# A change to a kernel

A Trainium2 kernel in Tile for eight cores. Each change is traced through the code before it is run; then its result is given, and at the end why.

## The reference

~~~python
import numpy as np
import jax
import jax.numpy as jnp
def _softmax(x, axis=-1):
    return jax.nn.softmax(x, axis=axis)
def _gelu(x):
    return jax.nn.gelu(x, approximate=True)
def _silu(x):
    return jax.nn.silu(x)
def _sigmoid(x):
    return jax.nn.sigmoid(x)
def _layernorm(x, axis=-1, eps=1e-05):
    m = jnp.mean(x, axis=axis, keepdims=True)
    v = jnp.var(x, axis=axis, keepdims=True)
    return (x - m) / jnp.sqrt(v + eps)
def _scatter_add(tgt, idx, src, axis=0):
    return tgt.at[idx].add(src)
def _segment_sum(src, seg, n):
    return jax.ops.segment_sum(src, seg, n)
kernel_name = 'mk_adj_resnorm_d1_adj_r2_546442'
def setup_float32(seed: int=0):
    np.random.seed(seed)
    _w = jnp.asarray
    def _rec_inputs():
        import jax
        import jax.numpy as jnp
        _gk = jax.random.key(0)
        x = 7.22e-05 + 1 * jax.random.normal(jax.random.fold_in(_gk, 1), (16, 512, 256), jnp.float32)
        _w = (1.0 + jnp.arange(512, dtype=jnp.float32)) ** (-0.5)
        _w = _w / _w.mean()
        _pij = jnp.clip(0.0078125 * _w[:, None] * _w[None, :], 0.0, 1.0)
        _a = jax.random.uniform(jax.random.fold_in(_gk, 2), (512, 512)) < _pij
        _a = jnp.logical_or(_a, jnp.swapaxes(_a, -1, -2))
        _a = jnp.logical_or(_a, jnp.eye(512, dtype=bool))
        _af = _a.astype(jnp.float32)
        _af = _af * jax.random.uniform(jax.random.fold_in(_gk, 3), (512, 512), jnp.float32, 0.05, 0.00390622)
        adj = _af
        return (x, adj)
    x, adj = _rec_inputs()
    def _L0_gnn_setup():
        import jax, jax.numpy as jnp
        import numpy as np
        B, N, D, T = (64, 128, 256, 3)
        def _lin(v, W, b):
            return jnp.einsum('...i,oi->...o', v, W) + b
        key = jax.random.key(0)
        ks = jax.random.split(key, 12)
        s2 = 1.0 / np.sqrt(2 * D)
        s1 = 1.0 / np.sqrt(D)
        return {'x': jax.random.normal(ks[0], (B, N, D), jnp.float32), 'in_mat': jax.random.uniform(ks[1], (N, N), jnp.float32) / N, 'out_mat': jax.random.uniform(ks[2], (N, N), jnp.float32) / N, 'w3_w': jax.random.normal(ks[3], (D, 2 * D), jnp.float32) * s2, 'w3_b': jnp.zeros((D,), jnp.float32), 'u3_w': jax.random.normal(ks[4], (D, D), jnp.float32) * s1, 'u3_b': jnp.zeros((D,), jnp.float32), 'w4_w': jax.random.normal(ks[5], (D, 2 * D), jnp.float32) * s2, 'w4_b': jnp.zeros((D,), jnp.float32), 'w5_w': jax.random.normal(ks[6], (D, 2 * D), jnp.float32) * s2, 'w5_b': jnp.zeros((D,), jnp.float32), 'u5_w': jax.random.normal(ks[7], (D, D), jnp.float32) * s1, 'u5_b': jnp.zeros((D,), jnp.float32)}
    _L0_gnn_all = _L0_gnn_setup()
    _L0_gnn_in = {k: v for k, v in _L0_gnn_all.items() if k in ('w3_w', 'w3_b', 'u3_w', 'u3_b', 'w4_w', 'w4_b', 'w5_w', 'w5_b', 'u5_w', 'u5_b')}
    del _L0_gnn_all
    return {'x': x, 'adj': adj, 'L0_gnn_w3_w': _L0_gnn_in['w3_w'], 'L0_gnn_w3_b': _L0_gnn_in['w3_b'], 'L0_gnn_u3_w': _L0_gnn_in['u3_w'], 'L0_gnn_u3_b': _L0_gnn_in['u3_b'], 'L0_gnn_w4_w': _L0_gnn_in['w4_w'], 'L0_gnn_w4_b': _L0_gnn_in['w4_b'], 'L0_gnn_w5_w': _L0_gnn_in['w5_w'], 'L0_gnn_w5_b': _L0_gnn_in['w5_b'], 'L0_gnn_u5_w': _L0_gnn_in['u5_w'], 'L0_gnn_u5_b': _L0_gnn_in['u5_b']}
def reference_float32(x, adj, L0_gnn_w3_w, L0_gnn_w3_b, L0_gnn_u3_w, L0_gnn_u3_b, L0_gnn_w4_w, L0_gnn_w4_b, L0_gnn_w5_w, L0_gnn_w5_b, L0_gnn_u5_w, L0_gnn_u5_b):
    import jax
    import jax.numpy as jnp
    def _L0_gnn_ref(x, in_mat, out_mat, w3_w, w3_b, u3_w, u3_b, w4_w, w4_b, w5_w, w5_b, u5_w, u5_b):
        import jax, jax.numpy as jnp
        import numpy as np
        B, N, D, T = (64, 128, 256, 3)
        def _lin(v, W, b):
            return jnp.einsum('...i,oi->...o', v, W) + b
        h = x
        for _ in range(T):
            a_in = jnp.einsum('nm,bmd->bnd', in_mat, h)
            a_out = jnp.einsum('nm,bmd->bnd', out_mat, h)
            av = jnp.concatenate([a_in, a_out], axis=-1)
            z = jax.nn.sigmoid(_lin(av, w3_w, w3_b) + _lin(h, u3_w, u3_b))
            r = jax.nn.sigmoid(_lin(av, w4_w, w4_b) + _lin(h, u3_w, u3_b))
            hv = jnp.tanh(_lin(av, w5_w, w5_b) + _lin(r * h, u5_w, u5_b))
            h = (1.0 - z) * h + z * hv
        return h
    x = _layernorm(x + _L0_gnn_ref(x, adj, adj, L0_gnn_w3_w, L0_gnn_w3_b, L0_gnn_u3_w, L0_gnn_u3_b, L0_gnn_w4_w, L0_gnn_w4_b, L0_gnn_w5_w, L0_gnn_w5_b, L0_gnn_u5_w, L0_gnn_u5_b), axis=-1)
    return x
_drawn_inputs = setup_float32
def setup_float32(seed=0):
    import zlib
    import numpy as np
    out = dict(_drawn_inputs(seed))
    spreads = {'L0_gnn_w3_b': (0.0, 0.46),
     'L0_gnn_u3_b': (0.0, 0.406),
     'L0_gnn_w4_b': (0.0, 0.8),
     'L0_gnn_w5_b': (0.0, 0.1),
     'L0_gnn_u5_b': (0.0, 0.1)}
    factors = {'L0_gnn_w3_w': 2.889, 'L0_gnn_w4_w': 7.03}
    for name, (base, spread) in spreads.items():
        noise = np.random.default_rng([zlib.crc32(name.encode()), seed]).standard_normal(out[name].shape)
        drawn = base * np.exp(spread * noise) if base else spread * noise
        out[name] = jnp.asarray(drawn.astype(out[name].dtype))
    for name, factor in factors.items():
        out[name] = (out[name] * factor).astype(out[name].dtype)
    return out
def setup_inputs():
    return {k: jnp.asarray(v).astype(jnp.bfloat16) for k, v in setup_float32(0).items()}
def reference(**inputs):
    out = reference_float32(**{k: v.astype(jnp.float32) for k, v in inputs.items()})
    return jax.tree.map(lambda v: v.astype(jnp.bfloat16), out)
~~~

## The kernel

This version passes the check below.

~~~python
from concourse import bass, mybir
from concourse.masks import make_identity
from concourse.replica_groups import get_cc_xor_peer_info
BF = mybir.dt.bfloat16
F32 = mybir.dt.float32
I32 = mybir.dt.int32
ACT = mybir.ActivationFunctionType
ALU = mybir.AluOpType
EPS = 1e-5
T = 3
GROUPS = [list(range(8))]
PIECES = [(b, t) for b in range(2) for t in range(4)]
NEAR_FAR = (2, 4, 5, 6, 7)
ARRIVALS = [(ci, lo, hi) for ci in range(8) for lo, hi in ([(1, 3), (4, 7)] if ci in NEAR_FAR else [(1, 7)])]
def input_shard_spec():
    return {"x": (("core_a", "core_b", "hbm"), None, None)}
def kernel(tc, ins, outs):
    nc = tc.nc
    out = outs[0]
    x, adj = ins["x"], ins["adj"]
    with (
        tc.sbuf_pool(name="c", bufs=1) as c,
        tc.sbuf_pool(name="w", bufs=2) as w,
        tc.sbuf_pool(name="s", bufs=4) as s,
        tc.psum_pool(name="pa", bufs=2) as pa,
        tc.psum_pool(name="pr", bufs=2) as pr,
        tc.psum_pool(name="pv", bufs=2) as pv,
        tc.psum_pool(name="pt", bufs=2) as pt,
        tc.manual_schedule(engines={mybir.EngineType.PE, mybir.EngineType.DVE, mybir.EngineType.Activation, mybir.EngineType.Pool}),
    ):
        xt = [c.tile([128, 4, 256], BF, name=f"x{b}") for b in range(2)]
        xv = [x[b].rearrange("(t p) d -> p t d", t=4) for b in range(2)]
        adj_sb = c.tile([128, 4, 512], BF, name="adj_sb")
        adjv = adj.rearrange("(t p) m -> p t m", t=4)
        adjT = c.tile([128, 4, 512], BF, name="adjT")
        xT = [c.tile([128, 2, 512], BF, name=f"xT{b}") for b in range(2)]
        rawT = {n: c.tile([128, 4, 256], BF, name=f"raw_{n}") for n in ("w4", "w5")}
        raw_w3 = c.tile([128, 2, 512], BF, name="raw_w3")
        WT = {n: c.tile([128, 2, 256], BF, name=f"{n}T") for n in ("u3", "w4", "w5", "d", "u5")}
        def wT(dst, n):
            nc.sync.dma_start_transpose(out=dst[:], in_=ins[f"L0_gnn_{n}_w"][:, :])
        nc.sync.dma_start(out=adj_sb[:, 0:1, :], in_=adjv[:, 0:1, :])
        nc.scalar.dma_start(out=adj_sb[:, 1:2, :], in_=adjv[:, 1:2, :])
        nc.sync.dma_start(out=adj_sb[:, 2:3, :], in_=adjv[:, 2:3, :])
        nc.scalar.dma_start(out=adj_sb[:, 3:4, :], in_=adjv[:, 3:4, :])
        dummy = c.tile([128, 512], BF, name="dummy")
        nc.vector.memset(dummy[:], 0.0)
        warm = s.tile([128, 1], F32, name="warm")
        nc.scalar.activation(warm[:], dummy[:, 0:1], ACT.Sigmoid)
        nc.sync.dma_start(out=xt[0][:], in_=xv[0])
        nc.sync.dma_start_transpose(out=xT[0][:], in_=x[0, :, :])
        wT(WT["u3"], "u3")
        wT(rawT["w4"], "w4")
        wT(rawT["w5"], "w5")
        wT(WT["u5"], "u5")
        nc.sync.dma_start(out=xt[1][:], in_=xv[1])
        nc.sync.dma_start_transpose(out=xT[1][:], in_=x[1, :, :])
        ident = c.tile([128, 128], BF, name="ident")
        make_identity(nc, ident[:])
        brows = c.tile([128, 128], BF, name="brows")
        nc.gpsimd.memset(brows[:], 0.0)
        for i, n in enumerate(("w3", "u3", "w4", "w5", "u5")):
            nc.gpsimd.dma_start(out=brows[2 * i:2 * i + 2, :], in_=ins[f"L0_gnn_{n}_b"].rearrange("(o p) -> o p", p=128))
        nc.gpsimd.dma_start(out=raw_w3[:], in_=ins["L0_gnn_w3_w"].rearrange("(o p) k -> p o k", p=128))
        nident = c.tile([128, 128], BF, name="nident")
        nc.gpsimd.tensor_scalar(nident[:], ident[:], -1.0, None, ALU.mult)
        zero = c.tile([128, 1], F32, name="zero")
        nc.gpsimd.memset(zero[:], 0.0)
        mhalf = c.tile([128, 2], F32, name="mhalf")
        nc.gpsimd.memset(mhalf[:], -0.5)
        bias = c.tile([128, 3, 2], F32, name="bias")
        bcol = c.tile([128, 5, 2], F32, name="bcol")
        def bias_cols():
            ps = pt.tile([128, 128], BF, name="ps_t")
            nc.tensor.transpose(ps[:], brows[:], ident[:])
            nc.vector.tensor_copy(bcol[:], ps[:, 0:10].rearrange("p (i o) -> p i o", o=2))
            for i, (a, b) in enumerate(((0, 1), (2, 1), (3, 4))):
                nc.gpsimd.tensor_add(bias[:, i, :], bcol[:, a, :], bcol[:, b, :])
        brow = c.tile([128, 256], BF, name="brow")
        nc.gpsimd.memset(brow[:], 0.0)
        for i, n in enumerate(("w5", "u5")):
            nc.sync.dma_start(out=brow[i:i + 1, :], in_=ins[f"L0_gnn_{n}_b"].rearrange("(a d) -> a d", a=1))
        ones = c.tile([128, 128], BF, name="ones")
        nc.gpsimd.memset(ones[:], 1.0)
        recv = [c.tile([128, 8, 256], BF, name=f"recv{i}") for i in range(len(PIECES))]
        ybf = [t[:, 0, :] for t in recv]
        stats9 = [c.tile([128, 9], F32, name=f"stats{i}") for i in range(len(PIECES))]
        for n in (512, 512, 512, 512, 256):
            ps = pv.tile([128, n], F32, name="ps_v")
            nc.tensor.matmul(ps[:], dummy[:, 0:128], dummy[:, 0:n], start=True, stop=True)
        def evac(o, i, eng):
            if eng == "v":
                nc.vector.tensor_copy(o, i)
            else:
                nc.scalar.copy(o, i)
        for t in range(4):
            ps = (pt if t % 2 else pa).tile([128, 4, 128], BF, name="ps_t" if t % 2 else "ps_a")
            for k in range(4):
                nc.tensor.transpose(ps[:, k, :], adj_sb[:, t, k * 128:(k + 1) * 128], ident[:])
            evac(adjT[:, :, t * 128:(t + 1) * 128], ps[:], "vavv"[t])
        s_w3 = c.tile([128, 2, 256], BF, name="s_w3")
        hT = [xT[0], xT[1]]
        htok = [xt[0], xt[1]]
        def mm(ps, W, src, o, start=False, stop=False):
            for k in range(2):
                nc.tensor.matmul(ps[:], W[:, k, o * 128:(o + 1) * 128], src[k], start=start and k == 0, stop=stop and k == 1, skip_group_check=True)
        class Step:
            def __init__(self, b, cols):
                self.b, self.cols = b, cols
                self.n = n = cols.stop - cols.start
                self.h = [hT[b][:, k, cols] for k in range(2)]
                self.aT = w.tile([128, 2, n], BF, name=f"aT_{n}")
                self.r = w.tile([128, 2, n], BF, name=f"r_{n}")
                self.z = w.tile([128, 2, n], BF, name=f"z_{n}")
                self.v = w.tile([128, 2, n], BF, name=f"v_{n}")
                self.rh = w.tile([128, 2, n], BF, name=f"rh_{n}")
                self.new = w.tile([128, 2, n], BF, name=f"new{b}_{n}")
            def agg(self, d, width=512):
                ps = pa.tile([128, self.n], F32, name="ps_a")
                for j in range(0, 512, width):
                    for k in range(4):
                        nc.tensor.matmul(ps[:, j:j + width], htok[self.b][:, k, d * 128:(d + 1) * 128], adjT[:, k, j:j + width], start=j == k == 0, stop=k == 3, skip_group_check=True)
                evac(self.aT[:, d, :], ps[:], "a")
            def hu(self):
                self.a = [self.aT[:, k, :] for k in range(2)]
                self.R = [pr.tile([128, self.n], F32, name="ps_r") for _ in range(2)]
                for o in range(2):
                    mm(self.R[o], WT["u3"], self.h, o, start=True)
            def w4(self):
                for o in range(2):
                    mm(self.R[o], WT["w4"], self.a, o, stop=True)
                    nc.scalar.activation(self.r[:, o, :], self.R[o][:], ACT.Sigmoid, bias=bias[:, 1, o:o + 1])
            def reset(self):
                for o in range(2):
                    nc.vector.tensor_mul(self.rh[:, o, :], self.r[:, o, :], self.h[o])
            def gate_r(self):
                self.w4()
                self.reset()
            def gate_v(self):
                self.V = [pv.tile([128, self.n], F32, name="ps_v") for _ in range(2)]
                for o in range(2):
                    mm(self.V[o], WT["w5"], self.a, o, start=True)
            def gate_z(self):
                for o in range(2):
                    mm(self.R[o], WT["d"], self.a, o, stop=True)
                    nc.scalar.activation(self.z[:, o, :], self.R[o][:], ACT.Sigmoid, bias=bias[:, 0, o:o + 1])
                nc.vector.tensor_mul(self.r[:], self.z[:], hT[self.b][:, :, self.cols])
                nc.vector.tensor_sub(self.r[:], hT[self.b][:, :, self.cols], self.r[:])
            def cand(self):
                for o in range(2):
                    mm(self.V[o], WT["u5"], [self.rh[:, k, :] for k in range(2)], o, stop=True)
                    nc.scalar.activation(self.v[:, o, :], self.V[o][:], ACT.Tanh, bias=bias[:, 2, o:o + 1])
            def zv(self, o):
                nc.vector.tensor_mul(self.v[:, o, :], self.v[:, o, :], self.z[:, o, :])
            def state(self, o):
                nc.vector.tensor_add(self.new[:, o, :], self.v[:, o, :], self.r[:, o, :])
            def out_v(self):
                self.cand()
                for o in range(2):
                    self.zv(o)
                    self.state(o)
            def to_tok(self):
                ht = w.tile([128, 4, 256], BF, name=f"htok{self.b}")
                for o in range(2):
                    nc.sync.dma_start_transpose(out=ht[:, :, o * 128:(o + 1) * 128], in_=self.new[:, o, :])
                return ht
        class Norm:
            def tok(self, t, src, I=None, start=False, stop=False):
                for o in range(2):
                    nc.tensor.matmul(self.Y[t][:, o * 128:(o + 1) * 128], src[:, o, t * 128:(t + 1) * 128], (I or ident)[:], start=start and o == 0, stop=stop, skip_group_check=True)
            def stats(self, t):
                self.st[t] = stats9[self.ci + t]
                nc.vector.bn_stats(self.st[t][:, 0:6], self.Y[t])
            def aggr(self, t):
                nc.vector.bn_aggr(self.mv[:, t, :], self.st[t][:])
            def rstd(self, t):
                nc.gpsimd.tensor_tensor(self.rs[:, t:t + 1], self.mv[:, t, 1:2], mhalf[:, 0:1], ALU.pow)
            def sd(self, t):
                nc.scalar.activation(self.rs[:, t:t + 1], self.mv[:, t, 1:2], ACT.Sqrt, bias=zero[:])
            def inv(self, t):
                nc.vector.reciprocal(self.rs[:, t:t + 1], self.rs[:, t:t + 1])
            def neg(self, t):
                self.nm = s.tile([128, 1], F32, name="nm")
                nc.vector.scalar_tensor_tensor(self.nm[:], self.mv[:, t, 0:1], -1.0, self.rs[:, t:t + 1], ALU.mult, ALU.mult)
            def apply(self, t, engine):
                mv, rs, y, ps = self.mv[:, t, 0:1], self.rs[:, t:t + 1], ybf[self.ci + t], self.Y[t]
                if engine == "a":
                    nc.scalar.activation(y, ps, ACT.Identity, bias=self.nm[:], scale=rs)
                else:
                    nc.vector.tensor_scalar(y, ps, mv, rs, ALU.subtract, ALU.mult)
            def center(self, t):
                nc.vector.tensor_scalar(ybf[self.ci + t], self.Y[t], self.mv[:, t, 0:1], None, ALU.subtract)
            def scale(self, t):
                nc.vector.tensor_scalar(ybf[self.ci + t], ybf[self.ci + t], self.rs[:, t:t + 1], None, ALU.mult)
        class Last(Norm):
            def __init__(self, b, t0, nt, hx):
                self.b, self.nt, self.n = b, nt, nt * 128
                self.cols = slice(t0 * 128, (t0 + nt) * 128)
                self.ci = b * 4 + t0
                self.h = [hT[b][:, k, self.cols] for k in range(2)]
                self.hf = hT[b][:, :, self.cols]
                self.hx = hx
                for n in ("l_a", "l_r", "l_z", "l_v", "l_rh", "l_p"):
                    setattr(self, n[2:], w.tile([128, 2, self.n], BF, name=f"{n}{self.n}"))
                self.V, self.st, self.Y = [None] * 2, [None] * 2, [None] * 2
                self.mv = s.tile([128, 2, 2], F32, name="mv")
                self.rs = s.tile([128, 2], F32, name="rs")
            def agg(self, engines):
                if self.nt == 2:
                    P = [pa.tile([128, 256], F32, name="ps_a")[:] for _ in range(2)]
                else:
                    A = pa.tile([128, 2, 128], F32, name="ps_a")
                    P = [A[:, d, :] for d in range(2)]
                for d in range(2):
                    for k in range(4):
                        nc.tensor.matmul(P[d], htok[self.b][:, k, d * 128:(d + 1) * 128], adjT[:, k, self.cols], start=k == 0 and (self.nt == 2 or d == 0), stop=k == 3, skip_group_check=True)
                    if self.nt == 2:
                        evac(self.a[:, d, :], P[d], engines[d])
                if self.nt == 1:
                    evac(self.a[:], A[:], engines)
            def front(self):
                if self.nt == 2:
                    self.R = [pr.tile([128, 256], F32, name="ps_r")[:] for _ in range(2)]
                else:
                    R = pr.tile([128, 2, 128], F32, name="ps_r")
                    self.R = [R[:, o, :] for o in range(2)]
                for o in range(2):
                    for k in range(2):
                        nc.tensor.matmul(self.R[o], WT["u3"][:, k, o * 128:(o + 1) * 128], self.h[k], start=k == 0 and (self.nt == 2 or o == 0), stop=False, skip_group_check=True)
            def gate(self, os, W, dst, bi):
                for o in os:
                    for k in range(2):
                        nc.tensor.matmul(self.R[o], WT[W][:, k, o * 128:(o + 1) * 128], self.a[:, k, :], start=False, stop=k == 1, skip_group_check=True)
                for o in os:
                    nc.scalar.activation(dst[:, o, :], self.R[o], ACT.Sigmoid, bias=bias[:, bi, o:o + 1])
            def gate_r(self):
                for os in ([0], [1]) if self.nt == 2 else ([0, 1],):
                    self.gate(os, "w4", self.r, 1)
            def gate_z(self, *os):
                self.gate(os, "d", self.z, 0)
            def rhm(self, sl=slice(0, 2)):
                nc.vector.tensor_mul(self.rh[:, sl, :], self.r[:, sl, :], self.hf[:, sl, :])
            def gate_v(self, o):
                if o == 0:
                    self.V = pv.tile([128, 2, 256], F32, name="ps_v")
                mm(self.V[:, o, :], WT["w5"], [self.a[:, k, :] for k in range(2)], o, start=o == 0)
            def out_k(self, k):
                for o in range(2):
                    nc.tensor.matmul(self.V[:, o, :], WT["u5"][:, k, o * 128:(o + 1) * 128], self.rh[:, k, :], start=False, stop=k == 1, skip_group_check=True)
            def tanh(self):
                for o in range(2):
                    nc.scalar.activation(self.v[:, o, :], self.V[:, o, :], ACT.Tanh, bias=bias[:, 2, o:o + 1])
            def zv(self):
                nc.vector.tensor_sub(self.p[:], self.v[:], self.hf)
                nc.vector.tensor_mul(self.v[:], self.p[:], self.z[:])
            def residual(self):
                nc.vector.tensor_add(self.v[:], self.v[:], self.hx)
            def gate_vt(self, i):
                sl = slice(i * 128, i * 128 + 128)
                V = pv.tile([128, 2, 128], F32, name="ps_v")
                for o in range(2):
                    mm(V[:, o, :], WT["w5"], [self.a[:, k, sl] for k in range(2)], o, start=o == 0)
                    nc.tensor.matmul(V[:, o, :], brow[:, o * 128:(o + 1) * 128], ones[:], start=False, stop=False, skip_group_check=True)
                self.V[i] = V
            def out_vt(self, i):
                sl = slice(i * 128, i * 128 + 128)
                for o in range(2):
                    mm(self.V[i][:, o, :], WT["u5"], [self.rh[:, k, sl] for k in range(2)], o, stop=True)
                nc.scalar.activation(self.v[:, :, sl], self.V[i][:], ACT.Tanh)
            def zh(self):
                nc.vector.tensor_mul(self.p[:], self.z[:], self.hf)
            def hx_zh(self):
                nc.vector.tensor_sub(self.hx, self.hx, self.p[:])
            def zvt(self, i):
                sl = slice(i * 128, i * 128 + 128)
                nc.vector.tensor_mul(self.v[:, :, sl], self.v[:, :, sl], self.z[:, :, sl])
            def tok_s(self, t):
                self.Y[t] = pt.tile([128, 256], F32, name="ps_t")[:]
                self.tok(t, self.v, start=True, stop=True)
            def tok_x(self, t):
                pool, name = (pt, "ps_t") if self.nt == 2 else (pa, "ps_a")
                self.Y[t] = pool.tile([128, 256], F32, name=name)[:]
                self.tok(t, self.hx, start=True)
        def h_plus_x(b, t0, eng):
            hx = c.tile([128, 2, 256], BF, name=f"hx{b}{t0}")
            cols = slice(t0 * 128, t0 * 128 + 256)
            eng.tensor_add(hx[:], hT[b][:, :, cols], xT[b][:, :, cols])
            return hx
        def halves_sum(n):
            for o in range(2):
                sl = slice(o * 128, (o + 1) * 128)
                nc.vector.tensor_add(WT[n][:, :, sl], rawT[n][:, 0:2, sl], rawT[n][:, 2:4, sl])
        full = slice(0, 512)
        A = Step(0, full)
        A.agg(0, 128)
        bias_cols()
        A.agg(1)
        A.hu()
        nc.vector.tensor_add(s_w3[:], raw_w3[:, :, 0:256], raw_w3[:, :, 256:512])
        ps = pt.tile([128, 2, 256], BF, name="ps_t")
        for k in range(2):
            for o in range(2):
                nc.tensor.transpose(ps[:, k, o * 128:(o + 1) * 128], s_w3[:, o, k * 128:(k + 1) * 128], ident[:])
        halves_sum("w4")
        A.w4()
        halves_sum("w5")
        nc.vector.tensor_sub(WT["d"][:], ps[:], WT["w4"][:])
        A.reset()
        A.gate_v()
        A.gate_z()
        A.out_v()
        seq = [(1, i, full, None) for i in range(1)]
        for i in range(1, T - 1):
            seq += [(0, i, full, None), (1, i, full, None)]
        def finish(st):
            htok[st.b] = st.to_tok()
            hT[st.b] = st.new
        finish(A)
        for t in stats9:
            nc.gpsimd.memset(t[:, 6:8], 0.0)
            nc.gpsimd.memset(t[:, 8:9], 256 * EPS)
        for b, i, cols, _ in seq:
            S = Step(b, cols)
            S.agg(0)
            S.agg(1)
            S.hu()
            S.gate_r()
            S.gate_v()
            S.gate_z()
            if (b, i) != (1, T - 2):
                S.out_v()
                finish(S)
                if (b, i) == (0, T - 2):
                    hx00, hx02 = (h_plus_x(0, t0, nc.gpsimd) for t0 in (0, 2))
        S.cand()
        C0 = Last(0, 0, 2, hx00[:])
        C0.agg("aa")
        C0.front()
        C0.gate_r()
        S.zv(0)
        S.state(0)
        S.zv(1)
        C0.rhm(slice(0, 1))
        S.state(1)
        C0.rhm(slice(1, 2))
        finish(S)
        hx10 = h_plus_x(1, 0, nc.gpsimd)
        with tc.collective(replica_groups=GROUPS, shared_outs=[t[:, 1:8] for t in recv], sems=len(ARRIVALS)) as cc:
            ov = out.rearrange("(r b) (t p) d -> b t p r d", b=2, t=4)
            def send(*cis):
                for arm in tc.SwitchCoreId([mybir.EngineType.Pool]):
                    rank = arm.logical % 8
                    if rank:
                        peer = get_cc_xor_peer_info(arm.logical, rank, node_id_4=arm.node_id_4)
                        for ci in cis:
                            g = next(i for i, (cj, lo, hi) in enumerate(ARRIVALS) if cj == ci and lo <= rank <= hi)
                            cc.remote_dma(recv[ci][:, rank], ybf[ci], remote_sem=cc.sems[g], pid=peer.peer_pid, routing_id=peer.peer_routing_id, dma_engine_mask=peer.peer_dma_mask)
                    elif 0 in cis:
                        cc.wait_entry_barrier(synchronizes=[t[:, 1:8] for t in recv])
            def store(*cis):
                for arm in tc.SwitchCoreId([mybir.EngineType.Pool, mybir.EngineType.SP]):
                    if arm.logical % 8:
                        continue
                    inc = [bin(get_cc_xor_peer_info(arm.logical + r, r, node_id_4=arm.node_id_4).peer_dma_mask).count("1") if r else 0 for r in range(8)]
                    for i, (ci, lo, hi) in enumerate(ARRIVALS):
                        if ci not in cis:
                            continue
                        b, t = PIECES[ci]
                        cc.wait_inc(cc.sems[i], sum(inc[lo:hi + 1]), acquire=[recv[ci][:, lo:hi + 1]])
                        lo = lo if lo > 1 else 0
                        nc.sync.dma_start(out=ov[b, t, :, lo:hi + 1, :], in_=recv[ci][:, lo:hi + 1])
            C1, C2 = Last(0, 2, 2, hx02[:]), Last(1, 0, 2, hx10[:])
            def new_v(L, P=None):
                L.gate_v(0)
                L.gate_v(1)
                if P:
                    P.tok_s(0)
                    P.tok_s(1)
                L.gate_z(0)
                L.out_k(0)
                L.gate_z(1)
                L.out_k(1)
                L.tanh()
            hx12 = h_plus_x(1, 2, nc.vector)
            new_v(C0)
            C1.agg("va")
            C1.front()
            C0.zv()
            C0.residual()
            C1.gate_r()
            C1.rhm(slice(0, 1))
            C1.rhm(slice(1, 2))
            new_v(C1, C0)
            C0.stats(0)
            C0.aggr(0)
            C0.rstd(0)
            C0.stats(1)
            C0.aggr(1)
            C0.rstd(1)
            C0.apply(0, "v")
            C2.agg("va")
            C0.neg(1)
            C0.apply(1, "a")
            send(0)
            send(1)
            store(0, 1)
            C2.front()
            C1.zv()
            C1.tok_x(0)
            C2.gate_r()
            C1.tok(0, C1.v, stop=True)
            C1.tok_x(1)
            C1.tok(1, C1.v, stop=True)
            C2.gate_vt(0)
            C1.stats(0)
            C1.aggr(0)
            C1.rstd(0)
            C2.rhm()
            C1.stats(1)
            C1.neg(0)
            C1.aggr(1)
            C1.rstd(1)
            C2.gate_z(0)
            C2.gate_z(1)
            C2.gate_vt(1)
            C1.apply(0, "a")
            send(2)
            C2.zh()
            C2.hx_zh()
            C1.neg(1)
            C2.out_vt(0)
            C2.out_vt(1)
            D, E = (Last(1, 2 + i, 1, hx12[:, :, i * 128:(i + 1) * 128]) for i in range(2))
            D.agg("a")
            C1.apply(1, "a")
            E.agg("a")
            C2.zvt(0)
            C2.zvt(1)
            store(2, 3)
            send(3)
            C2.tok_x(0)
            C2.tok(0, C2.v, stop=True)
            for L in (D, E):
                L.front()
                L.gate_r()
            C2.tok_x(1)
            C2.tok(1, C2.v, stop=True)
            C2.stats(0)
            C2.aggr(0)
            C2.rstd(0)
            C2.center(0)
            D.rhm()
            C2.stats(1)
            C2.scale(0)
            send(4)
            C2.aggr(1)
            E.rhm()
            C2.rstd(1)
            D.gate_z(0, 1)
            D.gate_vt(0)
            D.out_vt(0)
            E.gate_z(0, 1)
            E.gate_vt(0)
            D.zh()
            D.zvt(0)
            C2.neg(1)
            C2.apply(1, "a")
            E.zh()
            store(4, 5)
            send(5)
            D.tok_x(0)
            D.tok(0, D.p, nident)
            D.tok(0, D.v, stop=True)
            E.out_vt(0)
            D.stats(0)
            D.aggr(0)
            D.rstd(0)
            E.tok_x(0)
            E.tok(0, E.p, nident)
            E.zvt(0)
            E.tok(0, E.v, stop=True)
            D.center(0)
            D.scale(0)
            E.stats(0)
            E.aggr(0)
            E.sd(0)
            E.center(0)
            E.inv(0)
            E.scale(0)
            store(6, 7)
            send(6, 7)
~~~

## The check

Each version is built for the chip and then run in the instruction-level simulator with its race detector on. The run must end, and the outputs must be finite and agree with the reference within bounds. A version can fail by a data race, a semaphore race, a deadlock, NaN or inf, wrong values, a read of memory that it has not written, or a refusal by the build. The simulator fills memory that was never written with NaN and refuses most reads of bytes that still belong to an earlier tile. Tile gives a tile its slot at its first write; tiles of one tag take their slots in the order in which the code first writes them, while other ready work may be reordered; a deadlock over slots is found when the kernel is built.

## Change 1, to the kernel above

~~~diff
--- before.py
+++ after.py
@@ -64,8 +64,6 @@
         nc.gpsimd.dma_start(out=raw_w3[:], in_=ins["L0_gnn_w3_w"].rearrange("(o p) k -> p o k", p=128))
         nident = c.tile([128, 128], BF, name="nident")
         nc.gpsimd.tensor_scalar(nident[:], ident[:], -1.0, None, ALU.mult)
-        zero = c.tile([128, 1], F32, name="zero")
-        nc.gpsimd.memset(zero[:], 0.0)
         mhalf = c.tile([128, 2], F32, name="mhalf")
         nc.gpsimd.memset(mhalf[:], -0.5)
         bias = c.tile([128, 3, 2], F32, name="bias")
@@ -175,10 +173,6 @@
                 nc.vector.bn_aggr(self.mv[:, t, :], self.st[t][:])
             def rstd(self, t):
                 nc.gpsimd.tensor_tensor(self.rs[:, t:t + 1], self.mv[:, t, 1:2], mhalf[:, 0:1], ALU.pow)
-            def sd(self, t):
-                nc.scalar.activation(self.rs[:, t:t + 1], self.mv[:, t, 1:2], ACT.Sqrt, bias=zero[:])
-            def inv(self, t):
-                nc.vector.reciprocal(self.rs[:, t:t + 1], self.rs[:, t:t + 1])
             def neg(self, t):
                 self.nm = s.tile([128, 1], F32, name="nm")
                 nc.vector.scalar_tensor_tensor(self.nm[:], self.mv[:, t, 0:1], -1.0, self.rs[:, t:t + 1], ALU.mult, ALU.mult)
@@ -192,6 +186,10 @@
                 nc.vector.tensor_scalar(ybf[self.ci + t], self.Y[t], self.mv[:, t, 0:1], None, ALU.subtract)
             def scale(self, t):
                 nc.vector.tensor_scalar(ybf[self.ci + t], ybf[self.ci + t], self.rs[:, t:t + 1], None, ALU.mult)
+            def center_neg(self, t):
+                nc.scalar.activation(ybf[self.ci + t], self.Y[t], ACT.Identity, bias=self.mv[:, t, 0:1], scale=-1.0)
+            def scale_neg(self, t):
+                nc.vector.tensor_scalar(ybf[self.ci + t], ybf[self.ci + t], self.rs[:, t:t + 1], -1.0, ALU.mult, ALU.mult)
         class Last(Norm):
             def __init__(self, b, t0, nt, hx):
                 self.b, self.nt, self.n = b, nt, nt * 128
@@ -452,10 +450,10 @@
             D.rhm()
             C2.stats(1)
             C2.scale(0)
-            send(4)
             C2.aggr(1)
             E.rhm()
             C2.rstd(1)
+            send(4)
             D.gate_z(0, 1)
             D.gate_vt(0)
             D.out_vt(0)
@@ -479,13 +477,13 @@
             E.tok(0, E.p, nident)
             E.zvt(0)
             E.tok(0, E.v, stop=True)
-            D.center(0)
-            D.scale(0)
+            D.center_neg(0)
+            D.scale_neg(0)
+            send(6)
             E.stats(0)
             E.aggr(0)
-            E.sd(0)
+            E.rstd(0)
             E.center(0)
-            E.inv(0)
+            store(6, 7)
             E.scale(0)
-            store(6, 7)
-            send(6, 7)
+            send(7)
~~~

### Trace

1. The diff, hunk by hunk.
   - Hunk 1 removes the `zero` tile and its memset on Pool.
   - Hunk 2 removes `sd` and `inv`.
   - Hunk 3 adds `center_neg` (Activation reads PSUM `Y[t]`, writes `ybf`) and `scale_neg` (DVE, in place on `ybf`).
   - Hunk 4 moves `send(4)` from before `C2.aggr(1)` to after `C2.rstd(1)`.
   - Hunk 5 replaces D's `center`/`scale` with the negated pair and sends piece 6 by itself. E takes `rstd` in place of `sd` plus `inv`. `store(6, 7)` now stands between `E.center(0)` and `E.scale(0)`, and `send(7)` comes last.

2. Removed names: does anything still read `zero`, `sd` or `inv`? The only reader of `zero` was `sd`, and the only callers of `sd` and `inv` were E's lines, which are replaced. The `warm` activation passes no bias. `mhalf` is filled by `nc.gpsimd.memset(mhalf[:], -0.5)` long before E's `rstd`. No dangling name remains.

3. The arithmetic of D's pair. `center_neg` uses `ACT.Identity` with `bias=self.mv[:, t, 0:1], scale=-1.0`. The Trainium skill, "ScalarE: Activation LUTs", gives func(scale * in + bias), so the result is mean - Y. `scale_neg` multiplies by `rs`, then by -1.0, giving (Y - mean) * rs, which is the wanted value. The bias is an F32 `[128, 1]` column written by `D.aggr(0)`; `rs` is F32, written by `D.rstd(0)`. The scalar operands are one pointer and one immediate, the output is SBUF bf16, and the source is PSUM read by Activation, which that engine may read. D's pair is legal and correct.

4. PSUM around `center_neg`. D.Y[0] is a `ps_a` tile because `self.nt == 1`; E.Y[0] is the next `ps_a` tile. With bufs=2 the tags run D.agg (slot 0), E.agg (slot 1), D.Y (slot 0), E.Y (slot 1), if the count is taken from D.agg. The two Y tiles lie in different slots, so PE writing E.Y does not touch the bank that Activation reads. `D.stats(0)` on DVE and `center_neg` on Activation share D.Y's bank, but `center_neg` needs `mv` from `D.aggr(0)`, which follows `D.stats(0)` on DVE through its data. No conflict of banks.

5. `E.rstd`. `nc.gpsimd.tensor_tensor(self.rs..., mv..., mhalf[:, 0:1], ALU.pow)` has only SBUF operands, so Pool may run it. The variance carries eps through `stats9` columns 6 to 8, as for the other pieces. It is written before `store(6, 7)` on Pool, so core 0's waits in the store block do not stand in front of it.

6. `send(4)`. It reads `ybf[4]`, written by `C2.center(0)` and `C2.scale(0)`, both earlier in code. Pool now does `C2.rstd(1)` first, which needs only `C2.aggr(1)` on DVE. Nothing in that chain waits for a remote core. `send(4)` still precedes `store(4, 5)`. Later timing only.

7. Who sends and who stores? In `send`, an arm with `rank` nonzero takes the xor peer of `arm.logical` and `rank`, that is the core of rank 0. So ranks 1 to 7 send to core 0, and rank 0 sends nothing. In `store`, `if arm.logical % 8: continue` leaves only rank 0 with work. For piece 6, `send(6)` follows `D.scale_neg(0)`; for piece 7, `send(7)` follows `E.scale(0)`. The remote ranks' data is therefore finished when sent. The increments per semaphore are unchanged: one remote DMA per rank and piece, the same `g`.

8. Does placing `store(6, 7)` before `send(7)` deadlock? Core 0's store waits for increments from ranks 1 to 7. On those ranks the store arm holds no wait and no DMA, so they go on to `E.scale(0)` and `send(7)`. Core 0's own `send(7)` is empty. No cycle arises: the ranks that send wait for nothing core 0 does after its entry barrier.

9. What does core 0's store read locally? For ci = 7, which is in `NEAR_FAR`, `ARRIVALS` gives (1, 3) and (4, 7). For the first, `cc.wait_inc(..., acquire=[recv[7][:, 1:4]])`, then `lo = lo if lo > 1 else 0` makes lo = 0 and the DMA is `out=ov[1, 3, :, 0:4, :], in_=recv[7][:, 0:4]`. Slot 0 of it is `ybf[7]`, since `ybf = [t[:, 0, :] for t in recv]`. So this DMA also carries core 0's own piece.

10. Which value of `ybf[7]` is there? E has `ci = 1 * 4 + 3 = 7`. The code order is `E.center(0)` (writes Y - mean into `ybf[7]`), `store(6, 7)` (reads `recv[7][:, 0:4]`), then `E.scale(0)` (reads and writes `ybf[7]`). Dependencies follow trace order: the store reads after center, and scale writes after that read. The store is thus ordered behind `E.center(0)` and ahead of `E.scale(0)`. The first version had `E.scale(0)` before `store(6, 7)`, so the read then came after scaling.

11. Could the ordering turn this into a race? The DMA's read and `E.scale(0)`'s write overlap in tracked bytes of one tile, so a write-after-read edge makes DVE wait for the DMA. On core 0 that holds `E.scale(0)` until the remote pieces have arrived, which step 8 shows will happen. It ends ordered, with the wrong content. No later line stores `ybf[7]` again on core 0, so nothing repairs `out`.

12. Piece 6 on core 0: ci = 6 gives the same 0:4 read, but `D.scale_neg(0)` stands before the store. It is complete. Pieces 0 to 5 keep their orders: `C2.scale(0)` and `C2.apply(1, "a")` both precede `store(4, 5)`.

13. Size of the error. The rows at r = 0, b = 1, t = 3, which are 128 rows of the 8192, come out as Y - mean without the factor 1/sqrt(var + eps). Y is x plus the state h; x has unit spread and h partly keeps x through the (1 - z) term, so the row spread should be above 1, perhaps 1.2 to 1.5. These rows would then be off by that factor, tenths for ordinary elements. The values are finite.

14. Weighing. Names, operands, PSUM slots, semaphore counts and the hang question all close. The one fault is certain on every schedule: core 0's piece 7 is stored centred but unscaled, because `store(6, 7)` precedes `E.scale(0)`. The forecast is wrong values; the doubt left is whether the bounds are loose enough to let 128 rows pass, and a small chance that the late write is reported as a race.

Verdict before the run: it gives wrong values (chance of passing: 5 in 100).

### Result

The version gave wrong values.

~~~text
AssertionError: relative error 2.744954e-02 > 2e-2
assert 0.02744953755377984 < 0.02
~~~

## Trying a fix

Steps 9 and 10 of the trace found this fault: core 0's store of piece 7 reads `recv[7][:, 0:4]`, slot 0 included, after `E.center(0)` and before `E.scale(0)`. The unscaled rows likely make up the relative error 2.744954e-02, against the bound 2e-2. The repair puts `store(6, 7)` after `E.scale(0)`.

~~~diff
--- before.py
+++ after.py
@@ -485,5 +485,5 @@
             E.rstd(0)
             E.center(0)
+            E.scale(0)
             store(6, 7)
-            E.scale(0)
             send(7)
~~~

With `E.scale(0)` ahead of `store(6, 7)`, slot 0 of `recv[7]` holds the centred and scaled rows when core 0 stores it, and `send(7)` still follows. The store before the last send is the order of the kernel that passed. `send(6)` now stands before `store(6, 7)`, as `send(0)` and `send(1)` stand before `store(0, 1)`. No count or tile changes. The doubt left is a second error, in the negated pair of D, hidden behind the first. Chance of passing: 93 in 100.

The patched version passed the check.

The run confirms that scaling piece 7 before core 0's store brings the output within the bounds, and that the negated pair of D, `send(6)` alone and E's `rstd` pass with it; it tests none of these hunks by itself, and nothing was run on a chip. The patch cures the fault. It gives up the early place of `store(6, 7)`; splitting it, with `store(6)` before `E.scale(0)` and `store(7)` after, should mend it too (not run).

## Why change 1 failed

A store carries what the lines before it left in its source, and a later write to the same bytes waits for that read. The rule comes from the program order that Tile keeps between conflicting accesses to one tile. Before the change `E.scale(0)` stood ahead of `store(6, 7)`, so core 0's own slot was final when it was read. A chip following the same dependencies would store the same wrong rows (not run).

The trace in hindsight. The forecast was right, and for the real cause: steps 9 and 10 decided it. Step 5 rests on a false premise: "core 0's waits in the store block do not stand in front of it" supposes Pool waits, while `cc.wait_inc` by default only declares a count and executes nothing; later accesses to the acquired slots, here the store's DMA, are held by it directly. Its conclusion stands.

Step 13's "perhaps 1.2 to 1.5" was a guess. If the check divides error norm by reference norm, which is not printed, 128 of 8192 rows give an error of about |sd - 1|/8, and the message then fits the low end. The result settles step 14's two doubts: the bounds caught 128 rows, and no race was reported first. The patched version's pass bears out step 3's arithmetic for D's pair.

To carry over. When a store is moved ahead of an in-place compute step, list every slice the store reads, including a core's own slot taken in by a widened range, and check that each holds its final value at that line.
